# A change to a kernel

A Trainium2 kernel in raw Bass. Each change is traced through the code before it is run; then its result is given, and at the end why.

## The inputs

From the reference program:

~~~python
kernel_name = 'mk_gps_d2_gnn_r8_ede1a0'
~~~

The reference program's inputs, by name, type and shape:

~~~text
x: float32 [384, 1024]
src: int32 [12288]
dst: int32 [12288]
edge_type_5: int32 [12288]
L0_gnn_edge_type_weights: float32 [4]
L0_gnn_wq: float32 [1024, 1024]
L0_gnn_bq: float32 [1024]
L0_gnn_wk: float32 [1024, 1024]
L0_gnn_bk: float32 [1024]
L0_gnn_wv: float32 [1024, 1024]
L0_gnn_bv: float32 [1024]
L0_gnn_wiq: float32 [1024, 1024]
L0_gnn_biq: float32 [1024]
L0_gnn_wik: float32 [1024, 1024]
L0_gnn_bik: float32 [1024]
L0_gnn_wiv: float32 [1024, 1024]
L0_gnn_biv: float32 [1024]
L0_gnn_wo: float32 [1024, 1024]
L0_gnn_bo: float32 [1024]
L0_mix_beta: float32 [16]
L0_mix_Wq: float32 [1024, 1024]
L0_mix_bq: float32 [1024]
L0_mix_Wk: float32 [1024, 1024]
L0_mix_bk: float32 [1024]
L0_mix_Wv: float32 [1024, 1024]
L0_mix_bv: float32 [1024]
L0_mix_Wo: float32 [1024, 1024]
L0_mix_bo: float32 [1024]
L0_ffn_wqkv: float32 [24, 1024]
L0_ffn_w1: float32 [8, 704, 1024]
L0_ffn_w2: float32 [8, 1024, 352]
L1_gnn_W: float32 [1024, 1024]
L1_gnn_a: float32 [1, 2048]
L1_mix_W_Q: float32 [1024, 1024]
L1_mix_W_K: float32 [1024, 1024]
L1_mix_W_V: float32 [1024, 1024]
L1_mix_W_fc: float32 [1024, 1024]
L1_mix_gamma: float32 [1024]
L1_mix_beta: float32 [1024]
L1_ffn_centroids: float32 [8, 1024]
L1_ffn_w1: float32 [8, 1024, 512]
L1_ffn_b1: float32 [8, 512]
L1_ffn_w2: float32 [8, 512, 1024]
L1_ffn_b2: float32 [8, 1024]
L1_ffn_gamma: float32 [8, 1024]
L1_ffn_beta: float32 [8, 1024]
~~~

## The kernel

This version passes the check below. Parts that the changes do not touch are left out, as marked.

~~~python
from contextlib import ExitStack
import numpy as np
import concourse.bass as bass
from concourse import mybir
F32 = mybir.dt.float32
F16 = mybir.dt.float16
BF16 = mybir.dt.bfloat16
I32 = mybir.dt.int32
U32 = mybir.dt.uint32
ALU = mybir.AluOpType
ACT = mybir.ActivationFunctionType
AX = mybir.AxisListType
P = 128
N = 384
NB = N // P
D = 1024
KB = D // P
# ... lines 18 to 21 left out
GT_ = 8
# ... lines 23 to 26 left out
NE = 8
F1 = 512
FB1 = F1 // P
SLOTS = 8
EPS = 1e-5
# ... lines 32 to 34 left out
CH_O = CH_B + 24
CH_L1 = CH_O + 16
CH_F1 = CH_L1 + 40
CHUNKS = CH_F1 + 64
UPW = 2 * 2 * F0
CAP = 128
LAST = F0 - 2 * P
ROUNDS = NB - 1
HC = CAP // 2
# ... lines 44 to 51 left out
C_GAM = 112
C_BET = 176
C_EW = 240
NCOLS = 244
TP0 = 2 * NB
T_A = TP0
T_B = T_A + 48
T_O = T_B + 16
T_LN2 = T_O
# ... lines 61 to 66 stand in the diff
PR_NUM = PR_KV + 8
EW, GL, G2, ZE, EL, AF = range(1, 7)
MIXED, ALBC, AFF = range(1, 4)
DIAG, CETS = range(1, 3)
class RouteSems:
    def __init__(self, sem, tag):
        self.assigned = sem(tag + "assigned")
        self.ranked = sem(tag + "ranked")
        self.flagged = sem(tag + "flagged")
        self.slots = sem(tag + "slots")
        self.listed = sem(tag + "listed")
        self.rows_known = sem(tag + "rows_known")
# ... lines 79 to 82 left out
class PassSems:
    def __init__(self, sem, tag, kind, over):
        self.gathered = sem(tag + "gathered")
        self.weights = over and sem(tag + "weights")
        self.xt_ready = sem(tag + "xt_ready")
        self.xt_done = sem(tag + "xt_done")
# ... lines 89 to 100 left out
        self.eng, self.sem, self.n, self.off = eng, sem, 0, 0
# ... lines 102 to 110 left out
def program(nc, x, stream, c32, c16, cols_d, edges_d, erows_d, up0_d, dn0_d, wqkv_d, cent_d,
            bo_g, bo_m, a_lr, gam_d, bet_d, b2_d,
            xs, ys, yo, keys_d, w_lo, w_hi, n_lo, n_hi, out):
    with ExitStack() as ctx:
        def sb(name, shape, dt=F32):
            return ctx.enter_context(nc.sbuf_tensor(name, shape, dt))
        def sem(name):
            return ctx.enter_context(nc.semaphore(name))
        ring = sb("ring", [P, SLOTS, 1024])
        xr = sb("xr", [P, NB, D])
        xn = sb("xn", [P, NB, D])
        xnT = sb("xnT", [P, KB, N])
        Y = sb("Y", [P, 6, KB * N])
        G = sb("G", [P, 9216])
        mask = sb("mask", [P, NB, N])
        CT = sb("CT", [P, NB, N])
        rows = sb("rows", [P, 2, D])
        k32 = sb("k32", [P, c32.shape[1]])
        k16 = sb("k16", [P, c16.shape[1]], F16)
        cols = sb("cols", [P, NCOLS])
        scale = sb("scale", [P, 64])
# ... lines 132 to 148 left out
        cent = sb("cent", [P, KB, NE])
# ... lines 150 to 152 left out
        mv = sb("mv", [P, NB, 2])
        ve = sb("ve", [P, NB])
# ... lines 155 to 157 left out
        rstd = sb("rstd", [P, NB])
# ... lines 159 to 165 left out
        bank = [ctx.enter_context(nc.psum_tensor(f"bank{i}", [P, 512], F32)) for i in range(8)]
        ident = k32[:, 0:128]
        bdx = k32[:, 128:258]
        bd = k32[:, 128:256]
        later = k32[:, 258:386]
        ones = k32[:, 386:514]
        iota8 = k32[:, 514:538].rearrange("p (b e) -> p b e", b=NB)
        ebase = k32[:, 538:562]
        beyond = k32[:, 562:563]
        same = k32[:, 563:691]
        hbase = k32[:, 691:715]
        iota = k16[:, 0:384]
# ... lines 178 to 183 stand in the diff
            return Y[:, s, :].rearrange("p (k n) -> p k n", k=KB)
        def YN(s):
            return Y[:, s, :].rearrange("p (b d) -> p b d", b=NB)
        landed = [sem(f"landed{r}") for r in range(SLOTS)]
        chunk_used = sem("chunk_used")
# ... lines 189 to 193 left out
        dn_in = sem("dn_in")
        dn_last = sem("dn_last")
        xs_stored = sem("xs_stored")
        back_in = [sem(f"back_in{b}") for b in range(NB)]
# ... lines 198 to 203 stand in the diff
        dstep = sem("dstep")
        astep = sem("astep")
        gstep = sem("gstep")
        var_ready = sem("var_ready")
# ... lines 208 to 210 left out
        pe_output = sem("pe_output")
        pe_input = sem("pe_input")
        xn_ready = sem("xn_ready")
# ... lines 214 to 244 left out
        block_done = sem("block_done")
# ... lines 246 to 249 left out
        product_taken = sem("product_taken")
        zf_done = sem("zf_done")
        xh_ready = sem("xh_ready")
# ... lines 253 to 263 left out
        S = G[:, 0:4 * NB * N].rearrange("p (u b n) -> p u b n", u=4, b=NB)
        PT = G[:, 4608:4608 + 4 * NB * N].rearrange("p (u b n) -> p u b n", u=4, b=NB)
        XgT = [Y[:, a, o:o + 1024].rearrange("p (k n) -> p k n", k=KB) for a, o in ((0, 0), (2, 1024))]
        Xg = Y[:, 0, 1024:2048]
# ... lines 268 to 270 left out
        hT = Y[:, 1, 1920:2432].rearrange("p (f n) -> p f n", f=4)
        ringf = ring[:].rearrange("p r n -> p (r n)")
        dnb = Y[0:LAST, 2, 0:1024]
        dnb_over = G[0:LAST, 8192:9216]
        slot = Y[:, 5, 0:1536].bitcast(F16).rearrange("p (b e n) -> p b e n", b=NB, e=NE)
# ... lines 276 to 281 stand in the diff
        CET = G[:, 1040:1040 + NB * N].rearrange("p (b n) -> p b n", b=NB)
        eT = G[:, 2304:2304 + NB * N].rearrange("p (b n) -> p b n", b=NB)
        dg = G[:, 3456:3456 + NB * P].rearrange("p (b n) -> p b n", b=NB)
        rden = Y[:, 3, 0:2 * N].rearrange("p (q n) -> p q n", q=2)
        rsm = G[:, 3860:3860 + NB]
        rsi = G[:, 3864:3864 + NB]
        a_l = Y[:, 5, 0:1024]
        a_r = Y[:, 5, 1024:2048]
        prod = Y[:, 5, 2048:3072]
        b2row = Y[:, 5, 2048:3072]
# ... lines 292 to 301 stand in the diff
        def _(sp):
            for b in range(NB):
                sp.dma_start(xr[:, b, :], x[b * P:(b + 1) * P, :]).then_inc(x_in[b], 16)
            def load(r, c):
                sp.dma_start(ring[:, r, :], stream[c]).then_inc(landed[r], 16)
# ... lines 307 to 314 left out
            def load_keys(layer):
                for q in range(2):
                    sp.dma_start(rows[:, q, :].rearrange("p (t n) -> p t n", t=GT_),
                                 keys_d[bass.ds((layer + HG * q) * GT_, GT_), :].unsqueeze(0)
                                 .to_broadcast([P, GT_, P])).then_inc(key_rows_in, 16)
            def next_chunk(g, r):
                sp.wait_ge(chunk_used, 8 * g - 7 + r)
                load(r, 8 * g + r)
# ... lines 323 to 337 left out
            def load_dn(e):
                sp.dma_start(ringf[:, 6144:8192].rearrange("p (k n) -> p k n", k=2),
                             dn0_d[e, 0:2 * P, :].rearrange("(k p) n -> p k n", p=P)).then_inc(dn_in, 16)
                sp.dma_start(dnb, dn0_d[e, 2 * P:F0, :]).then_inc(dn_in, 16)
            for j in range(4):
                sp.wait_ge(chunk_used, CH_L1 - 8 + ((j + 1) * UPW - 1) // 1024 + 1)
                load_up(0, j)
            sp.wait_ge(chunk_used, CH_L1)
# ... lines 346 to 350 left out
            def next_up(e):
                for j in range(4):
                    sp.wait_ge(M0.up_used, 4 * e - 3 + j)
                    load_up(e, j)
            next_up(1)
            with sp.Fori(2, NE) as e:
                next_up(e)
                sp.wait_ge(M0.dn_used, e - 1)
                load_dn(e - 1)
            sp.wait_ge(M0.up_used, 4 * NE)
            for b in range(NB):
                sp.wait_ge(back_in[b], 32)
            for r in range(6):
                load(r, CH_L1 + r)
# ... lines 365 to 377 stand in the diff
                    sp.wait_ge(quarter_in[r], 16 * NE + 32 * i)
                sp.dma_start(w2_of[i][r], stream[CH_F1 + 16 * i + 8 + r]).then_inc(quarter_in[r % 4], 16)
            def load_b2(i):
# ... lines 381 to 400 stand in the diff
                    sp.wait_ge(M1s.up_used, 4 * i - 7 + j)
                    for r in (j, 4 + j):
                        load_w1(i, r)
            for i in range(1, PAIRS):
                if i < PAIRS - 1:
                    for j in range(4):
                        sp.wait_ge(M1s.dn_used, 4 * i - 3 + j)
# ... lines 408 to 411 left out
                sp.wait_ge(M1s.y_done, i)
# ... lines 413 to 418 left out
        def _(pool):
# ... lines 420 to 463 left out
            pool.wait_ge(xn_ready, NB)
            for b in range(NB):
                pool.tensor_tensor(xr[:, b, :], xr[:, b, :], rows[:, 0, :], ALU.add).then_inc(bias_added, 1)
            pool.wait_ge(bias_added, NB)
            pool.dma_start(rows[:, 0, :], gam_d.to_broadcast([P, D])).then_inc(l1_rows_in, 16)
            pool.dma_start(rows[:, 1, :], bet_d.to_broadcast([P, D])).then_inc(l1_rows_in, 16)
            def gather(dst, src, col, done):
# ... lines 471 to 483 stand in the diff
                for b in range(NB):
                    for c in range(choices):
                        gather(back[:, c * NB + b, :], ys, 8 + c * NB + b, back_in[b])
            def overflow(R, S, kind, choices, rounds, last):
                for v in range(rounds * NE):
# ... lines 489 to 491 left out
                    if kind == 0:
                        for j in range(4):
                            pool.dma_start(G[:, j * UPW:(j + 1) * UPW], up0_d[e, j]).then_inc(S.weights, 16)
# ... lines 495 to 498 left out
                    else:
                        for r in range(SLOTS):
                            c = CH_F1 + 16 * (e // 2) + 8 * (r // 4) + 4 * (e % 2) + r % 4
                            pool.dma_start(G[:, r * 1024:(r + 1) * 1024], stream[c]).then_inc(S.weights, 16)
                        pool.dma_start(b2row, b2_d[e].to_broadcast([P, D])).then_inc(S.weights, 16)
# ... lines 504 to 527 left out
        def _(act):
# ... lines 529 to 534 left out
            def store_block(src, b):
                act.dma_start(xs[b * P:(b + 1) * P, :], src[:, b, :]).then_inc(xs_stored, 16)
            def seed(n, b=0, z=NB):
                act.wait_ge(var_ready, n + 1)
                act.activation(lnv[:, b:z], ve[:, b:z], ACT.Sqrt).then_inc(rstd_seed, 1)
# ... lines 540 to 560 left out
            def evict_T(layer, m):
                if isinstance(layer, int):
                    dst = Y[:, layer, m * N:(m + 1) * N]
                    sc = scale[:, layer * 8 + m:layer * 8 + m + 1]
                    bi = sbias[:, layer * 8 + m:layer * 8 + m + 1]
                else:
                    dst = Y[:, bass.ds(layer, 1), m * N:(m + 1) * N].rearrange("p a n -> p (a n)")
# ... lines 568 to 592 left out
            with act.Fori(0, 2) as j:
                for m in range(KB):
                    act.wait_ge(chunk_used, CH_B + 8 * j + m + 1)
                    act.activation(Y[:, bass.ds(j, 1), m * N:(m + 1) * N].rearrange("p a n -> p (a n)"),
                                   bank[m % 2][:, 0:N], ACT.Identity,
                                   bias=sbias[:, bass.ds(j * 8 + 48 + m, 1)],
                                   scale=scale[:, bass.ds(j * 8 + 48 + m, 1)]).then_inc(t_evicted, 1)
# ... lines 600 to 643 left out
            def rows_T(S, v, kind, e, buf=0):
                for i in range(2):
# ... lines 646 to 649 left out
                    else:
                        for k in range(4):
                            g = 8 * e + 4 * i + k
                            last = act.activation(XgT[buf][:, 4 * i + k, :], bank[i][:, k * P:(k + 1) * P], ACT.Identity,
                                                  scale=cols[:, bass.ds(g + C_GAM, 1)],
                                                  bias=cols[:, bass.ds(g + C_BET, 1)])
                    last.then_inc(S.xt_done, 1)
            def act_hidden(S, v, kind, e):
# ... lines 658 to 660 left out
                else:
                    act.wait_ge(S.ht_ready, v + 1)
                    for f in range(FB1):
                        last = act.activation(hT[:, f, :], bank[4][:, f * P:(f + 1) * P], ACT.Relu,
                                              bias=cols[:, bass.ds(4 * e + C_B1 + f, 1)])
                    last.then_inc(S.ht_done, 1)
            def output(S, v, kind, rows_out, free):
# ... lines 668 to 675 left out
                act.dma_start(rows_out[bass.ds(v * CAP, CAP), :], Yb).then_inc(S.y_stored, 16)
            def act_experts(S):
# ... lines 678 to 688 left out
                with act.Fori(1, NE // 2 - 1) as i:
                    for q in range(2):
                        turn(2 * i + q, q)
                turn(NE - 2, 0)
# ... lines 693 to 708 stand in the diff
                    for a in range(2):
                        g = C_B1 + 4 * (2 * i + a) + f
                        last = act.activation(hT[:, f, a * HC:(a + 1) * HC],
                                              bank[4][:, f * P + a * HC:f * P + (a + 1) * HC], ACT.Relu,
                                              bias=cols[:, g:g + 1])
                last.then_inc(M1s.ht_done, 1)
# ... lines 715 to 743 left out
            for half in range(2):
                act.wait_ge(chunk_used, CH_L1 + 16 + 4 * half + 4)
# ... lines 746 to 748 left out
                                   ACT.Copy).then_inc(hkv_done, 1)
            act.wait_ge(act_input, EL)
            act.activation(Y[:, 5, :], Y[:, 5, :], ACT.Exp).then_inc(act_output, 1)
# ... lines 752 to 769 stand in the diff
            act_overflow(R1, O1, 1, 1, ROUNDS1)
        @block.tensor
        def _(pe):
            def turn_block(base, normed_before, b):
                pe.wait_ge(xn_ready, normed_before + b + 1)
                for i in range(2):
                    pe.wait_ge(t_evicted, base + 2 * b + i - 1)
                    for k in range(4):
                        last = pe.transpose(bank[i][:, k * P:(k + 1) * P],
                                            xn[:, b, (4 * i + k) * P:(4 * i + k + 1) * P], ident)
                    last.then_inc(tp_ready, 1)
            def logits(base, W, n, b):
                pe.wait_ge(t_evicted, base + 2 * b + 2)
                for k in range(KB):
                    last = pe.matmul(bank[2][:, b * n:(b + 1) * n], xtok(k, b), W[:, k, :],
# ... lines 785 to 796 stand in the diff
                        last.then_inc(chunk_used, 1)
                if b < NB - 1 and stop:
                    last.then_inc(block_done, 1)
            def chunk_T(r, rhs, free, arrived, to):
                pe.wait_ge(landed[r], arrived)
# ... lines 802 to 805 left out
                last.then_inc(chunk_used, 1)
            def chunk_N(r, lhs, k0, half, arrived, start, stop, before=None):
                pe.wait_ge(landed[r], arrived)
                for k in range(2):
                    for b in range(NB):
                        if before:
                            before(k, b)
                        last = pe.matmul(bank[2 + 3 * half + b][:], lhs(k0 + k, b),
                                         ring[:, r, k * 512:(k + 1) * 512],
                                         start=(start and k == 0), stop=(stop and k == 1), skip_group_check=True)
                last.then_inc(chunk_used, 1)
            def layer_N(g, lhs, arrived, wait_half):
# ... lines 818 to 822 left out
            def tok(area):
                v = YT(area)
                return lambda k, b: v[:, k, b * P:(b + 1) * P]
            def xtok(k, b):
                return xnT[:, k, b * P:(b + 1) * P]
            def first_keys():
                pe.wait_ge(edges_ready, 2)
                for g in range(2):
                    for t in range(GT_):
                        dst = bank[4 + 2 * g + t // 4][:, (t % 4) * P:(t % 4 + 1) * P]
# ... lines 833 to 930 left out
            arrived = 16 * (CH_O // 8 + 2)
            pe.wait_ge(biases_and_gates_in, 64)
            for b in range(NB):
# ... lines 934 to 936 left out
                block_rows(b, gnn_slots, tok(4), arrived, False, True)
                if b:
                    if b == 1:
                        pe.wait_ge(x1_done, NB)
                    logits(T_LN2, wqkv, 3 * NE, b - 1)
# ... lines 942 to 955 stand in the diff
                    pe.wait_ge(R.slots, e + 1 if turns == NE else min(e, 1) + 1)
                    for b in range(NB):
                        last = pe.matmul(bank[3 if e == 0 else 4][:, e:e + 1], of(b, e), token[:, b:b + 1],
# ... lines 959 to 961 left out
            def turn_rows(S, v, first=False):
                pe.wait_ge(S.gathered, 16 * v + 16)
                if not first:
                    pe.wait_ge(S.xt_done, 2 * v)
                for i in range(2):
# ... lines 967 to 969 left out
                    last.then_inc(S.xt_ready, 1)
            def up(S, v, kind, W, arrived, buf=0):
                pe.wait_ge(S.xt_done, 2 * v + 2)
# ... lines 973 to 1076 left out
            def arr(g):
                return lambda r: 16 * (CH_L1 // 8 + g + 1)
# ... lines 1079 to 1102 left out
            for a in range(8):
                if a == 0:
                    pe.wait_ge(product_taken, 1)
                if a >= 2:
                    pe.wait_ge(product_taken, PR_KV + a - 1)
# ... lines 1108 to 1111 left out
            def attend(a):
                pe.wait_ge(t_evicted, T_Q + a + 1)
                if a < 2:
                    pe.wait_ge(product_taken, PR_KV)
                else:
                    pe.wait_ge(product_taken, PR_NUM + a - 1)
# ... lines 1118 to 1120 left out
            for m in range(KB):
                if m == 0:
                    pe.wait_ge(product_taken, PR_NUM)
                chunk_T(m, lambda k: xnT[:, k, :], T_Q + m - 1, arr(3)(m), m % 2)
# ... lines 1125 to 1153 stand in the diff
                                             XgT[i % 2][:, 2 * j + k, a * HC:(a + 1) * HC], w1_of[i][4 * a + j][:, k * 512:(k + 1) * 512],
                                             start=(j == 0 and k == 0), stop=(j == 3 and k == 1),
                                             skip_group_check=True)
                    last.then_inc(M1s.up_used, 1)
            def down_pair(i):
                pe.wait_ge(M1s.ht_done, i + 1)
                if i:
                    pe.wait_ge(M1s.y_done, i)
                for kk in range(2):
                    for half in range(2):
                        j = 2 * kk + half
                        pe.wait_ge(quarter_in[j], 16 * NE + 32 * i + 32)
                        for k in range(2):
                            for a in range(2):
                                last = pe.matmul(bank[5 + half][a * HC:(a + 1) * HC, :],
                                                 hT[:, 2 * kk + k, a * HC:(a + 1) * HC],
                                                 w2_of[i][4 * a + j][:, k * 512:(k + 1) * 512],
# ... lines 1171 to 1189 stand in the diff
                    down_pair(i - 1)
                if i + 2 < PAIRS:
                    turn_pair_rows(i + 2)
                turn_hidden(M1s, i, 1)
# ... lines 1194 to 1196 left out
        def _(v):
            step = Chain(v, dstep)
            tt, ts, stt = v.tensor_tensor, v.tensor_scalar, v.scalar_tensor_tensor
            def half_stats(src, b, half):
                return v.bn_stats(st[:, b, 6 * half:6 * half + 6], src[:, b, half * 512:(half + 1) * 512])
            def aggregate(b):
# ... lines 1203 to 1208 stand in the diff
                if z == b + 1:
                    step(stt(nwt[:, b:z], rs0[:, b:z], rs0[:, b:z], ve[:, b:z], ALU.mult, ALU.mult))
                else:
                    step(tt(nwt[:, b:z], rs0[:, b:z], rs0[:, b:z], ALU.mult))
                    step(tt(nwt[:, b:z], nwt[:, b:z], ve[:, b:z], ALU.mult))
                step(ts(nwt[:, b:z], nwt[:, b:z], -0.5, 1.5, ALU.mult, ALU.add))
                step(tt(rstd[:, b:z], rs0[:, b:z], nwt[:, b:z], ALU.mult))
            def rstds(n, src, waits=None):
                for b in range(NB):
                    if waits:
                        waits(b)
                    half_stats(src, b, 0)
                    step(half_stats(src, b, 1))
                    aggregate(b)
                rstd_of(n)
# ... lines 1224 to 1226 left out
            def normalise(dst, src, done):
                for b in range(NB):
                    normalise_block(dst, src, b, done)
            rstds(0, xr, lambda b: v.wait_ge(x_in[b], 16))
# ... lines 1231 to 1233 left out
            ts(spw[:, 3, :], spw[:, 2, :], 1.0, None, ALU.add).then_inc(act_input, 1)
# ... lines 1235 to 1256 left out
            def dedup(layer, q):
# ... lines 1258 to 1270 left out
                g8 = bass.ds(group * 8, GT_)
# ... lines 1272 to 1325 left out
            def read_scores(g):
# ... lines 1327 to 1329 left out
                for a in range(2):
# ... lines 1331 to 1333 left out
                    v.tensor_tensor_reduce(out=S[:, u, b, :], in0=bank[2 * (g % 2) + a][:, 0:N], in1=mask[:, b, :],
                                           scale=-1.0, scalar=3e38, op0=ALU.add, op1=ALU.min,
# ... lines 1336 to 1368 left out
            for b in range(NB):
                if b < NB - 1:
                    v.wait_ge(block_done, b + 1)
                else:
                    v.wait_ge(chunk_used, CH_O + 16)
# ... lines 1374 to 1380 left out
            def small(a, n):
                return w[:, a:a + n]
# ... lines 1383 to 1393 left out
            m1, m2, i1, dlt = small(3, 3), small(6, 3), small(9, 3), small(0, 3)
            eq = small(96, 24)
            eq3 = eq.rearrange("p (b e) -> p b e", b=NB)
            oh1 = small(120, 24).rearrange("p (b e) -> p b e", b=NB)
            oh2 = small(144, 24).rearrange("p (b e) -> p b e", b=NB)
            def bc(t, n=NE):
                return t.unsqueeze(2).to_broadcast([P, NB, n])
            def first_max(l3, mx, dst, i1=i1):
                step(v.tensor_reduce(mx, l3, AX.X, ALU.max))
# ... lines 1403 to 1410 stand in the diff
            dest, kept, sc, sco = small(768, 6), small(774, 6), small(780, 6), small(786, 6)
            cmax = small(792, 1)
            def b3(t):
# ... lines 1414 to 1431 stand in the diff
                    for e in range(1, NE):
                        one_hot_slots(e, posm).then_inc(R.slots, 1)
                else:
                    half_slots(2, NE).then_inc(R.slots, 1)
                v.wait_ge(R.listed, 2)
                n = NE if R is R0 else PAIRS
                v.tensor_copy(idx[:, 1:n], bank[4][:, 1:n]).then_inc(R.rows_known, 1)
                step(ts(cmax, cmax, float(cap), None, ALU.is_gt))
                layer = 0 if R is R0 else 1
                v.tensor_copy(flag[:, layer:layer + 1], cmax).then_inc(R.flagged, 1)
            def rows_back(oh, rows_, c, score, out_):
                step(tt(b3(ohk), oh, b3(inr), ALU.mult))
                step(tt(t24, ohk, rows_, ALU.mult))
                step(v.tensor_reduce(kept[:, 3 * c:3 * c + 3], b3(ohk), AX.X, ALU.add))
                step(v.tensor_reduce(dest[:, 3 * c:3 * c + 3], b3(t24), AX.X, ALU.add))
# ... lines 1447 to 1453 stand in the diff
                step(ts(inr, rank, float(cap), None, ALU.is_lt))
                for c in range(len(ohs)):
                    rows_back(ohs[c], rowid, c, ss[c], sc)
# ... lines 1457 to 1477 left out
                last.then_inc(S.y_done, 1)
            def v_experts():
                with v.Fori(0, NE) as e:
# ... lines 1481 to 1493 stand in the diff
                chain = Chain(v, ostep[layer])
                ohs, ss = [oh1, oh2][:choices], [m1, m2][:choices]
                with v.If(over > 0):
# ... lines 1497 to 1532 left out
                    for m in range(n):
# ... lines 1534 to 1536 left out
                        stt(xr[:, b, :], Xg, sco[:, m:m + 1], xr[:, b, :], ALU.mult, ALU.add).then_inc(S.turn, 1)
                    v.wait_ge(S.turn, rounds * NE + n + 1)
            v.wait_ge(pe_output, MIXED)
# ... lines 1540 to 1546 left out
            tt(pr3, pr3, m24.unsqueeze(2).to_broadcast([P, 24, NE]), ALU.subtract).then_inc(act_input, 1)
# ... lines 1548 to 1552 left out
            step(v.tensor_reduce(l24, pr3, AX.X, ALU.add))
            step(v.reciprocal(s24, s24))
            step(tt(lg, l24, s24, ALU.mult))
# ... lines 1556 to 1562 stand in the diff
            step(ts(m1, dlt, 1.0, None, ALU.add))
            step(v.reciprocal(m1, m1))
            step(tt(m2, dlt, m1, ALU.mult))
            scores(R0, [oh1, oh2], [m1, m2], CAP, ebase)
# ... lines 1567 to 1597 left out
            stt(eT[:], CET[:], 0.1, CET[:], ALU.mult, ALU.min).then_inc(act_input, 1)
# ... lines 1599 to 1608 left out
            for half in range(2):
                for b in range(NB):
                    v.wait_ge(product_ready, 3 * half + b + 1)
                    ts(t_[:, b, half * 512:(half + 1) * 512], bank[2 + 3 * half + b][:], rsi[:, b:b + 1], None,
                       ALU.mult).then_inc(product_taken, 1)
            v.wait_ge(product_taken, PR_KV)
            ts(Y[:, 5, :], Y[:, 4, :], 0.0, None, ALU.min).then_inc(act_input, 1)
            for a in range(8):
                v.wait_ge(product_ready, PR_KV + a + 1)
                tt(kvbd[:, a, :], bank[a % 2][:, 0:P], bd, ALU.mult)
                ts(ksbd[:, a, :], bd, bank[a % 2][:, P:P + 1], None, ALU.mult).then_inc(product_taken, 1)
# ... lines 1620 to 1622 left out
            step(stt(xf, Y[:, 5, :], -1.0, xf, ALU.add, ALU.add))
            for a in range(8):
                v.wait_ge(product_ready, PR_NUM + a + 1)
                r_ = rden[:, a % 2, :]
# ... lines 1627 to 1665 stand in the diff
            step(v.tensor_reduce(m1, gat3, AX.X, ALU.add))
            scores(R1, [oh1], [m1], HC, hbase)
            v_pairs()
            v.wait_ge(feats_added, NB)
            v_overflow(R1, O1, 1, 1, 1, HC, ROUNDS1, 40)
            for b in range(NB):
                v.wait_ge(back_in[b], 48)
                stt(xr[:, b, :], back[:, b, :], sc[:, b:b + 1], xr[:, b, :], ALU.mult, ALU.add).then_inc(y_ready, 1)
# ... lines 1674 to 1682 left out
def weight_stream(I):
# ... lines 1684 to 1694 left out
    stream = np.concatenate(parts)
    assert stream.shape[0] == CHUNKS
    return stream
def constants():
    f = np.float32
    part, col = np.arange(P)[:, None], np.arange(P)[None, :]
    ident = (part == col).astype(f)
    bd = (part // DH == col // DH).astype(f)
    headcol = (part // DH == np.arange(2)[None, :]).astype(f)
    later = (col > part).astype(f)
    iota8 = np.tile(np.arange(NE, dtype=f) + 100, (P, NB))
    beyond = (TABLE + part).astype(f)
    same = later + f(2.0 ** -8)
# ... lines 1708 to 1714 stand in the diff
    from concourse.bass_utils import run_bass_kernel_spmd as run
    I = {k: np.asarray(a) for k, a in inputs.items()}
    c32, c16 = constants()
    def col(a, m=KB):
        return a.reshape(m, P).T
    cols = np.concatenate(
# ... lines 1721 to 1750 left out
~~~

## The check

Each version is built for the chip and then run in the instruction-level simulator with its race detector on. The run must end, and the outputs must be finite and agree with the reference within bounds. A version can fail by a data race, a semaphore race, a deadlock, NaN or inf, wrong values, a read of memory that it has not written, or a refusal by the build. The simulator fills memory that was never written with NaN and refuses most reads of bytes that still belong to an earlier tile.

## Change 1, to the kernel above

~~~diff
--- before.py
+++ after.py
@@ -61,6 +61,7 @@
 T_LN3 = T_LN2 + 2 * NB
 T_Q = T_LN3 + 2 * NB
 T_FE = T_Q + 8
+D_FC = NB - 1
 N_K = 2 * NB
 N_V = N_K + 2 * NB
 PR_KV = 2 * NB
@@ -178,6 +179,8 @@
         id16 = k16[:, 384:512]
         id384 = k16[:, 512:640]
         token = k16[:, 640:643]
+        later16 = k16[:, 644:772]
+        ones16 = k16[:, 772:900]
         def pair_banks(i):
             return ((0, 1), (3, 7))[i % 2]
         def YT(s):
@@ -198,6 +201,8 @@
         R0, R1 = RouteSems(sem, "r0_"), RouteSems(sem, "r1_")
         M0, M1s = PassSems(sem, "m0_", 0, False), PassSems(sem, "m1_", 1, False)
         O0, O1 = PassSems(sem, "o0_", 0, True), PassSems(sem, "o1_", 1, True)
+        odd_gathered = sem("odd_gathered")
+        upper_done = sem("upper_done")
         l1_rows_in = sem("l1_rows_in")
         b2_in = sem("b2_in")
         ostep = [sem("o0_step"), sem("o1_step")]
@@ -276,6 +281,7 @@
         hslot = Y[:, 5, 0:768].bitcast(F16).rearrange("p (b e n) -> p b e n", b=NB, e=NE)
         back = Y[:, 3:5, :].rearrange("p a (c d) -> p (a c) d", c=NB)
         w = Y[:, 1, :]
+        A16 = w[:, 800:812].bitcast(F16).rearrange("p (b e) -> p b e", b=NB)
         kvbd = G[:, 0:1024].rearrange("p (a c) -> p a c", a=8)
         ksbd = G[:, 7776:8800].rearrange("p (a c) -> p a c", a=8)
         V1 = G[:, 4608:4608 + NB * 1040].rearrange("p (b a c) -> p b a c", b=NB, a=8)
@@ -292,10 +298,12 @@
         def thirds(t):
             return [t[:, i * 1024:(i + 1) * 1024] for i in range(3)]
         flat = [t[:].rearrange("p a n -> p (a n)") for t in (mask, CT, xnT)]
-        w1_even = [ring[:, r, :] for r in range(SLOTS)]
-        w2_even = [G[:, r * 1024:(r + 1) * 1024] for r in range(SLOTS)]
-        w1_odd = thirds(Y[:, 4, :]) + [flat[0][:, 0:1024], flat[1][:, 0:1024]] + thirds(flat[2])
-        w2_odd = thirds(Y[:, 3, :]) + [rows[:, 0, :], rows[:, 1, :], Y[:, 5, 1024:2048]] + thirds(Y[:, 2, :])[0::2]
+        g8 = [G[:, r * 1024:(r + 1) * 1024] for r in range(9)]
+        w1_even = thirds(Y[:, 4, :]) + [flat[0][:, 0:1024], flat[1][:, 0:1024], Y[:, 5, 1024:2048], g8[1], g8[2]]
+        w2_even = g8[3:7] + [rows[:, 1, :], g8[0], g8[7], rows[:, 0, :]]
+        w1_odd = [ring[:, r, :] for r in range(SLOTS)]
+        w2_odd = thirds(Y[:, 3, :]) + thirds(flat[2]) + thirds(Y[:, 2, :])[0::2]
+        Xgs = [Xg, g8[8]]
         w1_of, w2_of = [w1_even, w1_odd] * 2, [w2_even, w2_odd] * 2
         block = ctx.enter_context(nc.Block())
         @block.sync
@@ -365,13 +373,14 @@
             sp.wait_ge(M0.dn_used, NE - 1)
             for r in range(6, 8):
                 load(r, CH_L1 + r)
-            with sp.Fori(CH_L1 // 8 + 1, CH_F1 // 8 + 1) as g:
+            with sp.Fori(CH_L1 // 8 + 1, CH_F1 // 8 - 1) as g:
                 for r in range(SLOTS):
-                    sp.wait_ge(chunk_used, 8 * g - 7 + r)
-                    load(r, 8 * g + r)
+                    next_chunk(g, r)
+            def load_first_w1(r):
+                sp.dma_start(w1_of[0][r], stream[CH_F1 + r]).then_inc(dn_in, 16)
             def load_w1(i, r):
-                if i:
-                    sp.wait_ge(landed[r], 16 * (CH_F1 // 8 + i))
+                if i > 1:
+                    sp.wait_ge(landed[r], 16 * (CH_F1 // 8 + i - 1))
                 sp.dma_start(w1_of[i][r], stream[CH_F1 + 16 * i + r]).then_inc(landed[r], 16)
             def load_w2(i, r):
                 if i and r < 4:
@@ -381,20 +390,30 @@
                 for a in range(2):
                     sp.dma_start(b2row[a * HC:(a + 1) * HC, :], b2_d[2 * i + a].to_broadcast([HC, D]))\
                         .then_inc(b2_in, 16)
+            for r in range(SLOTS):
+                next_chunk(CH_F1 // 8 - 1, r)
+                if r == 3:
+                    sp.wait_ge(product_taken, PR_NUM + 1)
+                if r >= 3:
+                    for n in range(2 * r - 6, 2 * r - 4):
+                        if n < SLOTS:
+                            load_first_w1(n)
+                        else:
+                            load_w2(0, n - SLOTS)
+            for r in range(2, 5):
+                load_w2(0, r)
             sp.wait_ge(product_taken, PR_NUM + 8)
-            for r in range(SLOTS):
+            for r in range(5, 7):
                 load_w2(0, r)
             load_b2(0)
-            for r in range(5):
+            for r in range(SLOTS):
+                sp.wait_ge(chunk_used, CH_F1 - 7 + r)
                 load_w1(1, r)
             sp.wait_ge(xn_ready, 4 * NB)
-            for r in range(6):
-                load_w2(1, r)
-            sp.wait_ge(pe_output, AFF)
-            for r in range(5, 8):
-                load_w1(1, r)
-            sp.wait_ge(xs_stored, 96)
-            for r in range(6, 8):
+            load_w2(0, 7)
+            sp.wait_ge(M1s.gathered, 16)
+            sp.wait_ge(odd_gathered, 16)
+            for r in range(SLOTS):
                 load_w2(1, r)
             for i in range(2, PAIRS):
                 for j in range(4):
@@ -471,13 +490,15 @@
                 pool.indirect_dma_start(dst, None, src, bass.IndirectOffsetOnAxis(ap=idx[:, col:col + 1], axis=0))\
                     .then_inc(done, 16)
             def experts(R, S, turns):
+                places = [Xg] if S is M0 else Xgs
+                n = len(places)
                 for e in range(turns):
                     pool.wait_ge(R.rows_known, 1 if e == 0 else 2)
                     if e == 0:
                         pool.wait_ge(xs_stored, 48 if S is M0 else 96)
-                    else:
-                        pool.wait_ge(S.xt_ready, 2 * e)
-                    gather(Xg, xs, e, S.gathered)
+                    elif e >= n:
+                        pool.wait_ge(S.xt_ready, 2 * (e - n + 1))
+                    gather(places[e % n], xs, e, S.gathered if e % n == 0 else odd_gathered)
             def give_back(R, S, choices, turns):
                 pool.wait_ge(R.dest_known, 1)
                 pool.wait_ge(S.y_stored, 16 * turns)
@@ -693,16 +714,15 @@
                 turn(NE - 1, 1, last=True)
                 output(S, NE - 1, 0, ys, True)
             def pair_rows_T(i):
-                for h in range(2):
-                    act.wait_ge(M1s.xt_ready, 2 * i + h + 1)
-                    for k in range(4):
-                        for a in range(2):
-                            g = 8 * (2 * i + a) + 4 * h + k
-                            last = act.activation(XgT[i % 2][:, 4 * h + k, a * HC:(a + 1) * HC],
-                                                  bank[pair_banks(i)[h]][:, k * P + a * HC:k * P + (a + 1) * HC], ACT.Identity,
-                                                  scale=cols[:, C_GAM + g:C_GAM + g + 1],
-                                                  bias=cols[:, C_BET + g:C_BET + g + 1])
-                    last.then_inc(M1s.xt_done, 1)
+                act.wait_ge(M1s.xt_ready, 2 * i + 1)
+                for k in range(4):
+                    for a in range(2):
+                        g = 8 * (2 * i + a) + k
+                        last = act.activation(XgT[i % 2][:, k, a * HC:(a + 1) * HC],
+                                              bank[pair_banks(i)[0]][:, k * P + a * HC:k * P + (a + 1) * HC], ACT.Identity,
+                                              scale=cols[:, C_GAM + g:C_GAM + g + 1],
+                                              bias=cols[:, C_BET + g:C_BET + g + 1])
+                last.then_inc(M1s.xt_done, 1)
             def pair_hidden(i):
                 act.wait_ge(M1s.ht_ready, i + 1)
                 for f in range(FB1):
@@ -752,18 +772,21 @@
             for m in range(KB):
                 act.wait_ge(chunk_used, CH_L1 + 24 + m + 1)
                 act.activation(YT(1)[:, m, :], bank[m % 2][:, 0:N], ACT.Sigmoid).then_inc(t_evicted, 1)
-            for n, b in ((7, 0), (8, 0), (9, 1)):
-                seed(n, b, b + 1)
+            def three_seeds(b):
+                for n in range(7 + 3 * b, 10 + 3 * b):
+                    seed(n, b, b + 1)
+            def store_features(b):
+                act.wait_ge(xh_ready, b + 1)
+                store_block(YN(3), b)
+            three_seeds(0)
+            store_features(0)
             evict_block(TP0 + 4 * NB, 0)
-            seed(10, 1, 2)
+            three_seeds(1)
+            store_features(1)
             evict_block(TP0 + 4 * NB, 1)
-            seed(11, 2, 3)
-            seed(12, 2, 3)
+            three_seeds(2)
             evict_block(TP0 + 4 * NB, 2)
-            seed(13)
-            for b in range(NB):
-                act.wait_ge(xh_ready, b + 1)
-                store_block(YN(2), b)
+            store_features(2)
             act.wait_ge(act_input, AF)
             act.activation(w[:, 24:48], w[:, 216:240], ACT.Sigmoid).then_inc(act_output, 1)
             act_pairs()
@@ -785,12 +808,12 @@
                                      start=(k == 0), stop=(k == KB - 1))
                 if b == NB - 1:
                     last.then_inc(pe_output, 1)
-            def block_rows(b, slots, lhs, arrived, start, stop):
+            def block_rows(b, slots, lhs, arrived, start, stop, half=1):
                 for r in slots:
                     if b == 0:
                         pe.wait_ge(landed[r], arrived)
                     for k in range(2):
-                        last = pe.matmul(bank[5 + b][:], lhs(2 * (r % 4) + k, b), ring[:, r, k * 512:(k + 1) * 512],
+                        last = pe.matmul(bank[2 + 3 * half + b][:], lhs(2 * (r % 4) + k, b), ring[:, r, k * 512:(k + 1) * 512],
                                          start=(start and r == slots[0] and k == 0),
                                          stop=(stop and r == slots[-1] and k == 1), skip_group_check=True)
                     if b == NB - 1:
@@ -942,14 +965,13 @@
             turn_block(T_LN2, NB, NB - 1)
             logits(T_LN2, wqkv, 3 * NE, NB - 1)
             def rank_rows(R):
-                A = w[:, 168:192].rearrange("p (b e) -> p b e", b=NB)
                 pe.wait_ge(R.assigned, 1)
                 for b in range(NB):
                     for a in range(b + 1):
-                        pe.matmul(bank[2][:, 96 + b * 8:96 + b * 8 + 8], later if a == b else ones, A[:, a, :],
+                        pe.matmul(bank[2][:, 96 + b * 8:96 + b * 8 + 8], later16 if a == b else ones16, A16[:, a, :],
                                   start=(a == 0), stop=(a == b))
                 for a in range(NB):
-                    last = pe.matmul(bank[2][:, 120:128], ones, A[:, a, :], start=(a == 0), stop=(a == NB - 1))
+                    last = pe.matmul(bank[2][:, 120:128], ones16, A16[:, a, :], start=(a == 0), stop=(a == NB - 1))
                 last.then_inc(R.ranked, 1)
             def list_rows(R, turns, of):
                 for e in range(turns):
@@ -1125,29 +1147,58 @@
                 if m:
                     attend(m - 1)
             attend(7)
-            def fc_first(k, b):
-                if k == 0 and b == 2:
-                    pe.wait_ge(product_taken, PR_NUM + 7)
-            for kk in range(4):
-                if kk == 3:
-                    pe.wait_ge(product_taken, PR_NUM + 8)
-                chunk_N(kk, tok(2), 2 * kk, 0, arr(4)(kk), kk == 0, kk == 3, fc_first if kk == 0 else None)
-            for b in range(NB):
-                block_rows(b, range(4, 8), tok(2), arr(4)(4), True, True)
-            for b in range(NB):
+            def attended(k):
+                return tok(2)(k, 0)
+            def fc_first_block(half):
+                for r in range(4 * half, 4 * half + 4):
+                    pe.wait_ge(landed[r], arr(4)(r))
+                    if half == 0:
+                        pe.wait_ge(product_taken, PR_NUM + 2 * r + 2)
+                    for k in range(2):
+                        last = pe.matmul(bank[2 + 3 * half][:], attended(2 * (r % 4) + k), ring[:, r, k * 512:(k + 1) * 512],
+                                         start=(r % 4 == 0 and k == 0), stop=(r % 4 == 3 and k == 1))
+                last.then_inc(block_done, 1)
+            def fc_block(b, half):
+                block_rows(b, range(4 * half, 4 * half + 4), tok(2), 0, True, True, half)
+            for half in range(2):
+                fc_first_block(half)
+            for half in range(2):
+                fc_block(1, half)
+            turn_block(T_FE, 3 * NB, 0)
+            fc_block(2, 0)
+            pe.wait_ge(zf_done, 2)
+            logits(T_FE, cent, NE, 0)
+            fc_block(2, 1)
+            for b in range(1, NB):
                 turn_block(T_FE, 3 * NB, b)
-                if b == 0:
-                    pe.wait_ge(zf_done, NB)
                 logits(T_FE, cent, NE, b)
             rank_rows(R1)
             list_rows(R1, PAIRS, lambda b, i: hslot[:, b, 2 * i:2 * i + 2, :].rearrange("p e n -> p (e n)"))
+            def turn_pair_rows(i):
+                pe.wait_ge(odd_gathered if i % 2 else M1s.gathered, 16 * (i // 2) + 16)
+                if i == 1:
+                    pe.wait_ge(R1.rows_known, 2)
+                if i >= 2:
+                    pe.wait_ge(M1s.xt_done, i - 1)
+                    pe.wait_ge(upper_done, i - 1)
+                for h in range(2):
+                    for k in range(4):
+                        last = pe.transpose(bank[pair_banks(i)[h]][:, k * P:(k + 1) * P],
+                                            Xgs[i % 2][:, (4 * h + k) * P:(4 * h + k + 1) * P], ident)
+                    last.then_inc(M1s.xt_ready, 1)
             def up_pair(i):
-                pe.wait_ge(M1s.xt_done, 2 * i + 2)
+                pe.wait_ge(M1s.xt_done, i + 1)
+                pe.wait_ge(upper_done, i + 1)
                 if i:
                     pe.wait_ge(M1s.h_ready, i)
                 for j in range(4):
-                    for r in (j, 4 + j):
-                        pe.wait_ge(landed[r], 16 * (CH_F1 // 8 + i + 1))
+                    if i == 0 and j == 2:
+                        turn_pair_rows(1)
+                    if i:
+                        for r in (j, 4 + j):
+                            pe.wait_ge(landed[r], 16 * (CH_F1 // 8 + i))
+                    elif j == 0:
+                        pe.wait_ge(dn_in, 32 * (NE - 1) + 16 * SLOTS)
                     for k in range(2):
                         for a in range(2):
                             last = pe.matmul(bank[2][a * HC:(a + 1) * HC, :],
@@ -1171,19 +1222,7 @@
                                                  start=(kk == 0 and k == 0), stop=(kk == 1 and k == 1),
                                                  skip_group_check=True)
                         last.then_inc(M1s.dn_used, 1)
-            def turn_pair_rows(i):
-                pe.wait_ge(M1s.gathered, 16 * i + 16)
-                if i == 1:
-                    pe.wait_ge(R1.rows_known, 2)
-                if i >= 2:
-                    pe.wait_ge(M1s.xt_done, 2 * i - 2)
-                for h in range(2):
-                    for k in range(4):
-                        last = pe.transpose(bank[pair_banks(i)[h]][:, k * P:(k + 1) * P],
-                                            Xg[:, (4 * h + k) * P:(4 * h + k + 1) * P], ident)
-                    last.then_inc(M1s.xt_ready, 1)
             turn_pair_rows(0)
-            turn_pair_rows(1)
             for i in range(PAIRS):
                 up_pair(i)
                 if i:
@@ -1203,6 +1242,8 @@
                 step(v.bn_aggr(mv[:, b, :], st[:, b, :]))
             def rstd_of(n, b=0, z=NB):
                 ts(ve[:, b:z], mv[:, b:z, 1], EPS, None, ALU.add).then_inc(var_ready, 1)
+                rstd_from(n, b, z)
+            def rstd_from(n, b, z):
                 v.wait_ge(var_ready, n + 1)
                 v.wait_ge(rstd_seed, n + 1)
                 step(v.reciprocal(rs0[:, b:z], lnv[:, b:z]))
@@ -1403,8 +1444,7 @@
                 step(tt(eq3, l3, bc(mx), ALU.is_equal))
                 step(stt(eq, eq, -100.0, k32[:, 514:538], ALU.mult, ALU.add))
                 step(v.tensor_reduce(i1, eq3, AX.X, ALU.min))
-                step(ts(i1, i1, 100.0, None, ALU.add))
-                step(tt(dst, iota8, bc(i1), ALU.is_equal))
+                step(stt(dst, iota8, -100.0, bc(i1), ALU.add, ALU.is_equal))
             A3 = small(168, 24).rearrange("p (b e) -> p b e", b=NB)
             rank, posm, posr, rowid = small(600, 24), small(624, 24), small(648, 24), small(672, 24)
             inr, ohk, t24 = small(696, 24), small(720, 24), small(744, 24)
@@ -1414,18 +1454,17 @@
                 return t.rearrange("p (b e) -> p b e", b=NB)
             def one_hot_slots(e, where):
                 for b in range(NB):
-                    last = ts(slot[:, b, e, :], iota[:, 0:CAP], where[:, b * 8 + e:b * 8 + e + 1], None, ALU.is_equal)
+                    last = ts(slot[:, b, e, :], iota[:, 1:CAP + 1], where[:, b * 8 + e:b * 8 + e + 1], None, ALU.is_equal)
                 return last
             def route(R, cap):
                 v.wait_ge(R.ranked, 1)
-                v.tensor_reduce(cmax, bank[2][:, 120:128], AX.X, ALU.max)
-                step(v.tensor_copy(rank, bank[2][:, 96:120]))
-                step(stt(posm, rank, 1.0, small(168, 24), ALU.add, ALU.mult))
-                step(ts(posm, posm, -1.0, None, ALU.add))
+                step(stt(posm, bank[2][:, 96:120], 1.0, small(168, 24), ALU.add, ALU.mult))
                 if R is R0:
                     one_hot_slots(0, posm).then_inc(R.slots, 1)
                 else:
                     half_slots(0, 2).then_inc(R.slots, 1)
+                v.tensor_copy(rank, bank[2][:, 96:120])
+                v.tensor_reduce(cmax, bank[2][:, 120:128], AX.X, ALU.max)
                 v.wait_ge(R.listed, 1)
                 v.tensor_copy(idx[:, 0:1], bank[3][:, 0:1]).then_inc(R.rows_known, 1)
                 if R is R0:
@@ -1447,7 +1486,7 @@
                 step(tt(out_[:, 3 * c:3 * c + 3], kept[:, 3 * c:3 * c + 3], score, ALU.mult))
             def half_slots(a, z):
                 return tt(hslot[:, :, a:z, :],
-                          iota[:, 0:HC].unsqueeze(1).unsqueeze(1).to_broadcast([P, NB, z - a, HC]),
+                          iota[:, 1:HC + 1].unsqueeze(1).unsqueeze(1).to_broadcast([P, NB, z - a, HC]),
                           b3(posm)[:, :, a:z].unsqueeze(3).to_broadcast([P, NB, z - a, HC]), ALU.is_equal)
             def scores(R, ohs, ss, cap, base):
                 step(tt(rowid, rank, base, ALU.add))
@@ -1481,13 +1520,27 @@
                     step.enter(e, 1)
                     v_hidden(M0, e, 0, step)
                     step.leave(NE)
+            def v_rows_T(i):
+                v.wait_ge(M1s.xt_ready, 2 * i + 2)
+                for k in range(4):
+                    for a in range(2):
+                        g = 8 * (2 * i + a) + 4 + k
+                        last = ts(XgT[i % 2][:, 4 + k, a * HC:(a + 1) * HC],
+                                  bank[pair_banks(i)[1]][:, k * P + a * HC:k * P + (a + 1) * HC],
+                                  cols[:, C_GAM + g:C_GAM + g + 1], cols[:, C_BET + g:C_BET + g + 1], ALU.mult, ALU.add)
+                last.then_inc(upper_done, 1)
             def v_pairs():
                 def b2_arrived(i):
                     v.wait_ge(b2_in, 32 * i + 32)
+                for i in range(2):
+                    v_rows_T(i)
                 v_hidden(M1s, 0, 1, step)
+                v_rows_T(2)
                 for i in range(1, PAIRS):
                     v_hidden(M1s, i, 1, step)
                     v_output(M1s, i - 1, b2_arrived, i > 1)
+                    if i == 1:
+                        v_rows_T(3)
                 v_output(M1s, PAIRS - 1, b2_arrived, True)
             def v_overflow(R, S, kind, layer, choices, cap, rounds, over_col):
                 over = v.value_load(flag[0:1, layer:layer + 1])
@@ -1556,7 +1609,8 @@
             first_max(lg3, m1, oh1)
             step(stt(lg3, oh1, -3e38, lg3, ALU.mult, ALU.add))
             first_max(lg3, m2, oh2)
-            tt(A3, oh1, oh2, ALU.add).then_inc(R0.assigned, 1)
+            tt(A16, oh1, oh2, ALU.add).then_inc(R0.assigned, 1)
+            step(tt(A3, oh1, oh2, ALU.add))
             tt(dlt, m2, m1, ALU.subtract).then_inc(act_input, 1)
             route(R0, CAP)
             v.wait_ge(act_output, G2)
@@ -1627,39 +1681,39 @@
                 step(ts(r_, bank[5 + 2 * (a % 2)][:, 0:N], 1e-8, None, ALU.add))
                 step(v.reciprocal(r_, r_))
                 tt(YT(2)[:, a, :], bank[4 + 2 * (a % 2)][:, 0:N], r_, ALU.mult).then_inc(product_taken, 1)
-            z3 = YN(3)
-            v.wait_ge(chunk_used, CH_L1 + 32 + 4)
-            for b in range(NB):
-                tt(z3[:, b, 0:512], bank[2 + b][:], xn[:, b, 0:512], ALU.add).then_inc(zf_done, 1)
-            for b in range(NB):
-                v.wait_ge(zf_done, b + 1)
-                half_stats(z3, b, 0)
-            for b in range(NB):
-                if b < NB - 1:
-                    v.wait_ge(block_done, NB + b)
-                else:
-                    v.wait_ge(chunk_used, CH_L1 + 40)
-                tt(z3[:, b, 512:1024], bank[5 + b][:], xn[:, b, 512:1024], ALU.add).then_inc(zf_done, 1)
-                v.wait_ge(zf_done, NB + b + 1)
-                step(half_stats(z3, b, 1))
+            z3, xh = YN(3), YN(3)
+            for b in range(NB):
+                for half in range(2):
+                    if b < NB - 1:
+                        v.wait_ge(block_done, D_FC + 2 * b + half + 1)
+                    else:
+                        v.wait_ge(chunk_used, CH_L1 + 36 + 4 * half)
+                    o = slice(half * 512, (half + 1) * 512)
+                    tt(z3[:, b, o], bank[2 + 3 * half + b][:], xn[:, b, o], ALU.add).then_inc(zf_done, 1)
+                    v.wait_ge(zf_done, 2 * b + half + 1)
+                    step(half_stats(z3, b, half))
                 aggregate(b)
-                rstd_of(7 + 2 * b, b, b + 1)
+                ts(ve[:, b:b + 1], mv[:, b:b + 1, 1], EPS, None, ALU.add).then_inc(var_ready, 1)
                 step(stt(z3[:, b, :], z3[:, b, :], mv[:, b, 0:1], rows[:, 0, :], ALU.subtract, ALU.mult))
+                rstd_from(7 + 3 * b, b, b + 1)
                 step(stt(xr[:, b, :], z3[:, b, :], rstd[:, b:b + 1], xr[:, b, :], ALU.mult, ALU.add))
                 half_stats(xr, b, 0)
                 step(half_stats(xr, b, 1))
                 aggregate(b)
-                rstd_of(8 + 2 * b, b, b + 1)
+                rstd_of(8 + 3 * b, b, b + 1)
                 normalise_block(xn, xr, b, xn_ready)
-            v.wait_ge(xn_ready, 4 * NB)
-            rstds(13, xn)
-            normalise(YN(2), xn, xh_ready)
+                step(stt(ve[:, b:b + 1], rstd[:, b:b + 1], rstd[:, b:b + 1], mv[:, b, 1:2], ALU.mult, ALU.mult))
+                ts(ve[:, b:b + 1], ve[:, b:b + 1], EPS, None, ALU.add).then_inc(var_ready, 1)
+                rstd_from(9 + 3 * b, b, b + 1)
+                v.wait_ge(xn_ready, 3 * NB + b + 1)
+                ts(xh[:, b, :], xn[:, b, :], rstd[:, b:b + 1], None, ALU.mult).then_inc(xh_ready, 1)
             v.wait_ge(pe_output, AFF)
             v.tensor_copy(small(216, 24), bank[2][:, 0:24]).then_inc(act_input, 1)
             v.wait_ge(act_input, AF)
             aff = small(216, 24).rearrange("p (b e) -> p b e", b=NB)
             first_max(aff, small(204, 3), oh1)
-            v.tensor_copy(A3, oh1).then_inc(R1.assigned, 1)
+            v.tensor_copy(A16, oh1).then_inc(R1.assigned, 1)
+            step(v.tensor_copy(A3, oh1))
             route(R1, HC)
             v.wait_ge(act_output, AF)
             step(tt(gat, small(120, 24), small(24, 24), ALU.mult))
@@ -1708,7 +1762,8 @@
     ebase = np.tile(np.arange(NE, dtype=f) * CAP, (P, NB))
     c32 = np.concatenate([ident, bd, headcol, later, np.ones((P, P), f), iota8, ebase, beyond, same, ebase / 2], 1)
     token = np.arange(N).reshape(NB, P).T
-    c16 = np.concatenate([np.tile(np.arange(N), (P, 1)), ident, ident * N, token], 1).astype(np.float16)
+    c16 = np.concatenate([np.tile(np.arange(N), (P, 1)), ident, ident * N, token, np.zeros((P, 1)), later,
+                          np.ones((P, P))], 1).astype(np.float16)
     return c32, c16
 def kernel(**inputs):
     import concourse.bacc as bacc
~~~

### Trace

1. Hunks in order.
   - `D_FC = 2`.
   - `later16`, `ones16` views of `k16`.
   - Semaphores `odd_gathered`, `upper_done`.
   - `A16` at `w[:, 800:812]`.
   - `w1_of`/`w2_of` storage remapped, and `Xgs` added with `g8[8]`.
   - SP: ring loop shortened, pair-0 `w1` counted on `dn_in`, `w2` and pair 1 loads re-gated.
   - Pool: two gather places.
   - ACT: lower half of the row eviction only; `three_seeds`, `store_features`.
   - PE: `block_rows` gets `half`, f16 ranking, FC reordered by block, `turn_pair_rows(1)` moved inside `up_pair(0)`.
   - DVE: `rstd_from`, `first_max` fused, one-based slots, `rank`/`cmax` later, `v_rows_T`, a per-block feature chain.
   - `c16` widened.

2. Constants. `c16` was 384+128+128+3 = 643 columns. One zero column gives 644, `later` ends at 772, ones at 900. The slices match. Growth is 514 bytes per partition. `A16` holds 12 fp32 words = 24 f16 values, above `cmax` at 792. 0/1 values are exact and sums accumulate in fp32.

3. Does `first_max` keep its value? `i1` is the minimum of `iota8 - 100*eq`, which is e for a hit. The new test is `(iota8 - 100) == i1`, the same as `iota8 == i1 + 100`. Slots: `posm = (rank+1)*A`, zero for unassigned, against `iota[:, 1:CAP+1]` = 1..128. A hit at rank 0 is 1, so column 0 matches. An f16 read from an odd element is element-aligned, which the Trainium skill's SBUF page permits. Overflow code that derives `posr` is left out.

4. `rank` and `cmax` are now unstepped. Who orders `step(ts(cmax...))` after them? They precede `half_slots(2, NE).then_inc(R.slots, 1)` (or the R0 loop) in the DVE queue. PE waits for that count before the last lists, and DVE then does `v.wait_ge(R.listed, 2)`. The round trip closes the read after write; `scores` comes after a further step. The late bank 2 reads precede `rows_known`, which the gather needs, and PE rewrites bank 2 only after that gather. `A3` is stepped before `route` reads it.

5. Pair-0 weights are written early. After `product_taken >= PR_NUM + 1`, SP writes at r=3 w1 0,1 (Y4), r=4 w1 2,3 (Y4, mask), r=5 w1 4,5 (CT, Y5 1024:2048), r=6 w1 6,7 (G 1024:3072), r=7 w2 0,1 (G 3072:5120). The stepped `stt(xf, Y[:, 5, :]...)` precedes that count, so Y5 is dead. CET, eT, rsi and V1 feed products taken by PR_NUM. `kvbd` (G 0:1024) and `ksbd` (7776:8800) are still read by `attend`; w2 5 = g8[0] and w2 6 = g8[7] sit after `sp.wait_ge(product_taken, PR_NUM + 8)`. `rows[:, 1, :]` is loaded before that line: its beta reader is in left-out lines. No printed line reads it later. `rows[:, 0, :]` waits for `xn_ready` 12.

6. Can SP deadlock there? At r=3 the count needs `attend(0)`, which PE reaches after Q chunk 1. All Q chunks belong to the preceding ring round and are already requested. No cycle.

7. Counts. Expert loads on `dn_in` are 7×32 = 224; eight more make 352, and `32 * (NE - 1) + 16 * SLOTS` = 352, waiting for all. `landed` ends FC at 16·F with F = CH_F1//8. Pair 1 gives F+1, and `up_pair(1)` waits F+1. Pair 2 loads after waiting F+1, giving F+2; pair 3 gives F+3, as waited. Pair 1 ring slot r waits for `chunk_used` CH_F1-7+r, which is block 2's last use of slot r. `quarter_in[j]` gets 32 per pair, unchanged.

8. FC on PE. Slot r of half 0 waits PR_NUM+2r+2 and reads k = 2r, 2r+1. Every later write has passed PR_NUM+8, so banks 4 to 7 are free. `block_done` starts at 2 (the old code waited 3 for its first FC block); now block 0 gives 3, 4 and block 1 gives 5, 6. DVE waits `2 + 2b + half + 1`, the same. Block 2 uses CH_L1+36 and +40. Logits into bank 2 wait `zf_done` 2, past its bank 2 read.

9. Does the block order lock? `turn_block` 0 needs `xn_ready` 10, from DVE block 0, from `block_done` 4 and seeds 7, 8. ACT next does seed 9, the store and evict 0, needing nothing more from PE. PE's block 2 then proceeds. Of `block_done`, DVE block 1 needs only 5 and 6, already issued. Fine for b=2 as well.

10. Feature chain. Seeds are 7,8,9 / 10,11,12 / 13,14,15, with one `var_ready` each. `ve` is rewritten only after `rstd_seed` was waited for and the readers stepped. Variance of `xn` is `rstd²·var` with mean zero, so `xn * rstd` is the second normalisation. Could the last step overwrite `rstd` under `normalise_block`? It follows several stepped operations behind that read on the strict FIFO DVE queue, and their waited increments cover the read. `xh` over `z3` follows the stepped read into `xr`. `xs_stored` reaches 96 before the first gather, and Y3 receives w2_odd only after `M1s.gathered` 16 and `odd_gathered` 16.

11. Gathers. With n=2, e=0 and 1 start free, e=2 waits `xt_ready` 2, e=3 waits 4. Each parity receives 16 then 32, and `16 * (i // 2) + 16` agrees. A second increment cannot start before PE passed the first wait, so no partial counts mix. For M0 n=1 gives the old counts. g8[8] is past `ksbd`'s last reader.

12. Pair pipeline. PE: up 0 (j 0,1), turn 1, up 0 (j 2,3), turn 2, hidden 0, up 1, down 0, turn 3, hidden 1. DVE: rows 0, rows 1 (`xt_ready` 4), hidden 0, rows 2 (6), hidden 1, output 0, rows 3 (8). Each of these waits on PE is met by something earlier on PE. `up_pair(3)` waits `upper_done` 4, which needs output 0, from `down_pair(0)`. ACT reads `pair_banks(i)[0]`, DVE `[1]`, different banks. XgT[0] is rewritten after turn 2, behind up 0 in matmul order. Turns 2 and 3 wait `xt_done` and `upper_done` i-1. `v_rows_T` has one PSUM input and [P,1] scalars, legal.

13. Odd storage: xnT's readers end before routing, Y2 0:1024 and 2048:3072 miss XgT[1] at 1024:2048, and hslot (0:768) misses w1 5. Even reuse waits `up_used` 1+j for pair 2, pair 0's own uses.

14. Weighing. No printed line gives a fault. The riskiest access is the early load over Y4, Y5 and G, closed by `product_taken >= PR_NUM + 1` behind the stepped `xf` update. What remains is hidden: beta's reader and the overflow's `posr`. The forecast is a pass.

Verdict before the run: it passes the check (chance of passing: 79 in 100).

### Result

The version passed the check. It also gave the right result on a Trainium2 chip.

## Why change 1 passed

A near version failed with a semaphore race:

~~~text
SemaphoreRace: DVE (I-7503) increments semaphore 158:m1_xt_done from 4 to 5 and is not ordered after PE (I-5417)'s wait for it >= 4, which can be met by Activation (I-3091) (incremented it to 3) and also by this update: on hardware the wait may pass after either.
~~~

From that version to this one:

~~~diff
--- before.py
+++ after.py
@@ -203,4 +203,5 @@
         O0, O1 = PassSems(sem, "o0_", 0, True), PassSems(sem, "o1_", 1, True)
         odd_gathered = sem("odd_gathered")
+        upper_done = sem("upper_done")
         l1_rows_in = sem("l1_rows_in")
         b2_in = sem("b2_in")
@@ -1179,5 +1180,6 @@
                     pe.wait_ge(R1.rows_known, 2)
                 if i >= 2:
-                    pe.wait_ge(M1s.xt_done, 2 * i - 2)
+                    pe.wait_ge(M1s.xt_done, i - 1)
+                    pe.wait_ge(upper_done, i - 1)
                 for h in range(2):
                     for k in range(4):
@@ -1186,5 +1188,6 @@
                     last.then_inc(M1s.xt_ready, 1)
             def up_pair(i):
-                pe.wait_ge(M1s.xt_done, 2 * i + 2)
+                pe.wait_ge(M1s.xt_done, i + 1)
+                pe.wait_ge(upper_done, i + 1)
                 if i:
                     pe.wait_ge(M1s.h_ready, i)
@@ -1526,5 +1529,5 @@
                                   bank[pair_banks(i)[1]][:, k * P + a * HC:k * P + (a + 1) * HC],
                                   cols[:, C_GAM + g:C_GAM + g + 1], cols[:, C_BET + g:C_BET + g + 1], ALU.mult, ALU.add)
-                last.then_inc(M1s.xt_done, 1)
+                last.then_inc(upper_done, 1)
             def v_pairs():
                 def b2_arrived(i):
~~~

The easiest place to break is the row eviction, now split between two engines. ACT's `pair_rows_T` evicts the lower half and DVE's `v_rows_T` the upper half of the same pair, and nothing orders one against the other.

The near version let both increment `xt_done`, with PE waiting for `2 * i + 2` in `up_pair` and `2 * i - 2` in `turn_pair_rows`. The message gives its rule: a wait for >= 4 that different increments can meet, with DVE's step from 4 to 5 not ordered after it. Nor is that step ordered after all the increments that the wait counted, which would also have made it safe. The wait is likely the one in `up_pair(1)`, and I-7503 likely `v_rows_T(2)`, since `turn_pair_rows(2)` is issued before that wait. By the code, three DVE halves (pairs 0, 1, 2) and one ACT half (pair 0) also make 4. PE could then multiply `XgT[1]` before its lower half was written (not run).

This version separates the counts. `last.then_inc(upper_done, 1)` belongs to DVE alone and `xt_done` to ACT alone. `up_pair` waits for `i + 1` on both, so each count names one eviction on one engine. `turn_pair_rows` waits for `i - 1` on both before it overwrites the banks of pair i-2.

The trace in hindsight. Step 12 decided the outcome: it laid out the PE and DVE orders, found the `upper_done` waits met, and found `XgT[0]` and the banks protected. It did not ask what a count shared by ACT and DVE would allow, which the near version's run shows to be the real risk. Step 14 instead ranked the early weight loads as riskiest. Step 5 left beta's reader, and step 3 `posr`, to left-out lines; the passing check shows no fault from either in the simulated run. The chip run gave the right result, which supports the order there but does not prove every schedule.

To carry over. When work counted on one semaphore is split between two engines that run unordered, check whether a wait's value can be reached by another mix of their increments, such as one engine running a pair ahead. Here a count per engine, both waited for, closes that.
